# A change to a kernel

A Trainium2 kernel in Tile for eight cores. Each change is traced through the code before it is run; then its result is given, and at the end why.

## The inputs

From the reference program:

~~~python
kernel_name = 'mk_conv_seq_d2_conv_nchw64_1021e3'
~~~

The reference program's inputs, by name, type and shape, before any split over the cores:

~~~text
x: bfloat16 [16, 64, 64, 64]
L0_conv_conv_w1: bfloat16 [64, 64, 3, 3]
L0_conv_conv_b1: bfloat16 [64]
L0_conv_conv_w2: bfloat16 [64, 64, 3, 3]
L0_conv_conv_b2: bfloat16 [64]
L0_conv_in_proj_w: bfloat16 [64, 256]
L0_conv_conv1d_w: bfloat16 [128, 1, 4]
L0_conv_conv1d_b: bfloat16 [128]
L0_conv_x_proj_w: bfloat16 [128, 36]
L0_conv_dt_proj_w: bfloat16 [4, 128]
L0_conv_dt_proj_b: bfloat16 [128]
L0_conv_A_log: bfloat16 [128, 16]
L0_conv_D: bfloat16 [128]
L0_conv_out_proj_w: bfloat16 [128, 64]
L1_conv_w_cam: bfloat16 [64, 64]
L1_conv_w_q: bfloat16 [32, 64]
L1_conv_w_k: bfloat16 [32, 64]
L1_conv_w_v: bfloat16 [64, 64]
L1_conv_w_bn: bfloat16 [64, 128]
~~~

## The kernel

This version passes the check below. Parts that the changes do not touch are left out, as marked.

~~~python
import concourse.bass as bass
import concourse.tile as tile
from concourse import mybir
from concourse.masks import make_identity
F32 = mybir.dt.float32
I32 = mybir.dt.int32
BF = mybir.dt.bfloat16
AF = mybir.ActivationFunctionType
ALU = mybir.AluOpType
AX = mybir.AxisListType
T = 1024
CHUNKS = (((0, 1024), (1024, 1024), (2048, 1024), (3072, 1024)),
          ((0, 1024), (1024, 1024), (2048, 1024), (3072, 512), (3584, 512)))
NS = 16
PIECES = (((0, 8),), ((0, 4), (4, 6), (6, 8)))
def input_shard_spec():
    return {"x": (("core_a", "core_b", "hbm"), None, None, None)}
def kernel(tc, ins, outs):
    nc = tc.nc
    out = outs[0]
    with tc.sbuf_pool(name="sb", bufs=1) as sb, tc.psum_pool(name="ps", bufs=1) as ps:
        K(tc, nc, ins, out, sb, ps).run()
class Im:
    pass
class InOrder:
    def __init__(self, tc, eng):
        self.tc, self.eng = tc, eng
    def __getattr__(self, name):
        f = getattr(self.eng, name)
        def g(*a, **k):
            return self.tc.keep_in_program_order(f(*a, **k))
        return g
class Engines:
    def __init__(self, tc, nc):
        self.dram_tensor = nc.dram_tensor
        for e in ("tensor", "vector", "scalar", "gpsimd", "sync"):
            setattr(self, e, InOrder(tc, getattr(nc, e)))
class K:
    def __init__(self, tc, nc, ins, out, sb, ps):
        self.tc, self.nc, self.ins, self.out, self.sb, self.ps = tc, Engines(tc, nc), ins, out, sb, ps
        self.raw = nc
        self.pw = {k[8:]: v for k, v in ins.items() if k.startswith("L0_conv_")}
        self.aw = {k[8:]: v for k, v in ins.items() if k.startswith("L1_conv_")}
        self.n = 0
    def t(self, shape, dt, tag, bufs=1):
        self.n += 1
        return (self.scan if tag in ("da", "dl") else self.sb).tile(shape, dt, name=f"{tag}_{self.n}", tag=tag, bufs=bufs)
    def big(self):
        self.n += 1
        return self.ps.tile([128, 1024], F32, name=f"big_{self.n}", tag="big", bufs=2)
    def yb(self):
        self.n += 1
        return self.ps.tile([128, 1024], F32, name=f"y_{self.n}", tag="y", bufs=1)
    def mm(self, shape=(128, 512), dt=F32):
        self.n += 1
        return self.ps.tile(list(shape), dt, name=f"m_{self.n}", tag="m", bufs=1)
    def av(self):
        self.n += 1
        return self.ps.tile([128, 512], F32, name=f"av_{self.n}", tag="av", bufs=1)
    def job(self, pe, evac, eng="v", first=True):
        self.mq[0 if first else 1].append((pe, evac, eng))
    def job_evac(self, eng="va"):
        if self.mp is not None and self.mp[2] in eng:
            ev, x, _ = self.mp
            self.mp = None
            ev(x)
            return True
        return False
    def job_start(self):
        if self.mp is None:
            for q in self.mq:
                if q:
                    pe, ev, e = q.pop(0)
                    self.mp = (ev, pe(), e)
                    return
    def later(self, d, f):
        assert d > 0
        self.misc.setdefault(self.hs + d, []).append(f)
    def run_misc(self):
        for f in self.misc.pop(self.hs, []):
            f()
        self.job_evac()
    def run(self):
        self.misc, self.hs = {}, 0
        scan_pool = self.tc.sbuf_pool(name="scan", bufs=1)
        self.scan = scan_pool.__enter__()
        self.hold, self.inflight, self.block = False, 0, False
        self.tail, self.sends, self.copies = False, [], []
        self.mq, self.mp = ([], []), None
        self.groups, self.units, self.cur_av, self.acc_ev = [], [], None, None
        self.t_dve = self.t_act = 0.0
        self.weights()
        self.conv_alloc()
        self.conv_weights(1)
        self.conv1(0, 16, True)
        self.conv1(16, 17, True)
        self.conv_weights(2)
        self.scan_weights()
        self.conv2(0, 16, True)
        im = [self.setup_image(0), self.setup_image(1)]
        self.pre([(im[0], 0)], [], True)
        steps = [(i, c, k) for i in range(2) for c in range(len(CHUNKS[i])) for k in range(NS // 2)]
        N = len(steps)
        def at(st, f):
            self.misc.setdefault(2 * st, []).append(f)
        at(-3, lambda: self.conv1(17, 33))
        at(0, lambda: self.conv2(16, 32))
        at(1, lambda: self.conv1(33, 49))
        at(3, self.attn_weights)
        at(2, lambda: self.pre([(im[0], 1)], [(im[0], 0), (im[0], 1)]))
        at(4, lambda: self.conv2(32, 48))
        at(5, lambda: self.conv1(49, 64))
        at(7, lambda: self.pre([(im[0], 2), (im[1], 2)], [(im[0], 2), (im[1], 2)]))
        at(9, lambda: self.conv2(48, 64))
        at(15, lambda: self.pre([(im[0], 3), (im[1], 3)], [(im[0], 3), (im[1], 3)]))
        at(23, lambda: self.pre([(im[1], 0), (im[1], 1)], [(im[1], 0), (im[1], 1)]))
        self.S = {}
        for s in range(-3, N + 2):
            if s + 3 < N:
                i, c, k = steps[s + 3]
                self.loads(s + 3, im[i], c, k)
            if 0 <= s + 2 < N:
                self.da(s + 2)
            for d in (1, 2):
                if 0 <= s + d < N and (s + d) % 4 == 3 == 2 * d - 1 or 0 <= s + d < N and d == 1 and (s + d) % 4 != 3:
                    self.dbu(s + d)
            for m in range(2):
                self.hs = 2 * s + m
                if 0 <= s < N:
                    self.scan1(s, m)
                self.run_misc()
                if 0 <= s < N:
                    f = self.S[s].n / T
                    self.fill((3.0 if s < 46 else 3.8) * f, 1.04 * f)
                self.job_start()
                while self.sends:
                    self.sends.pop(0)()
            if 0 <= s < N:
                self.hc(s)
            if 2 <= s <= N + 1:
                self.sums(s - 2)
                i, c, k = steps[s - 2]
                if k == NS // 2 - 1:
                    self.later(2, lambda i=i, c=c: self.post(im[i], c))
        for f in self.copies:
            f()
        scan_pool.__exit__(None, None, None)
        recv_pool = self.tc.sbuf_pool(name="recv", bufs=1)
        self.recv = recv_pool.__enter__()
        self.tail, self.nb = True, 0
        while self.misc or self.work() or self.mp or any(self.mq):
            self.hs += 1
            self.run_misc()
            if self.work():
                self.unit()
            self.job_start()
            while self.sends:
                self.sends.pop(0)()
        recv_pool.__exit__(None, None, None)
    def fill(self, dve, act):
        self.t_dve += dve
        self.t_act += act
        while self.work() and not self.block and self.t_act + 0.9 <= self.t_dve:
            self.unit()
            self.t_act += 0.9
            if not self.job_evac("a"):
                self.job_start()
        if not self.work():
            self.t_act = max(self.t_act, self.t_dve)
    def weights(self):
# ... lines 171 to 174 left out
        for k in (1, 2):
            wb = t([128, 128, 9], BF, "h", 4)
            nc.vector.memset(wb[0:64, 64:128, :], 0.0)
            nc.vector.memset(wb[64:128, 0:64, :], 0.0)
            b0 = t([128, 1], BF, f"cb{k}b")
            self.wb.append((wb, b0))
        def conv_dma(k):
            wb, b0 = self.wb[k - 1]
            for im in range(2):
                (nc.scalar, nc.sync)[im].dma_start(
                    out=wb[64 * im:64 * im + 64, 64 * im:64 * im + 64, :].rearrange("p a b -> p (a b)"),
                    in_=pw[f"conv_w{k}"].rearrange("o i a b -> o (i a b)"))
            for im in range(2):
                nc.scalar.dma_start(out=b0[64 * im:64 * im + 64, :], in_=pw[f"conv_b{k}"][:].unsqueeze(1))
        conv_dma(1)
        nc.sync.dma_start(out=self.xin[:, 0:18, :], in_=xf[:, 0:18, :])
        conv_dma(2)
        D = self.D = {}
        def load(name, shape):
            if name not in D:
                D[name] = t(shape, BF, *{"c1": ("fw", 2), "wj": ("res", 2)}.get(name, (name,)))
            return nc.sync.dma_start
        for im in range(2):
            load("win", [128, 256])(out=D["win"][64 * im:64 * im + 64, :], in_=pw["in_proj_w"][:, :])
# ... lines 199 to 207 left out
        for r0, r1 in ((18, 34), (34, 64)):
            nc.sync.dma_start(out=self.xin[:, r0:r1, :], in_=xf[:, r0:r1, :])
        load("wq", [32, 64])(out=D["wq"][:], in_=aw["w_q"][:, :])
        load("wk", [32, 64])(out=D["wk"][:], in_=aw["w_k"][:, :])
# ... lines 212 to 214 left out
        for im in range(2):
            load("wo", [128, 2, 64])(out=D["wo"][:, im, :], in_=pw["out_proj_w"][:, :])
        self.wo = D["wo"]
        idf = t([128, 128], F32, "idf")
        make_identity(self.raw, idf[:])
        idb = t([128, 128], BF, "idb")
        nc.vector.tensor_copy(idb[:], idf[:])
        self.idf, self.idb = idf, idb
    def conv_weights(self, k):
        nc, t = self.nc, self.t
        wb, b0 = self.wb[k - 1]
        wt = t([128, 9, 128], BF, f"cwt{k}")
        for n0, n1, tag in ((0, 5, "m"), (5, 9, "av")):
            p = self.ps.tile([128, 5, 128], BF, name=f"cwp{k}{n0}", tag=tag, bufs=1)
            for j in range(n0, n1):
                self.nc.tensor.transpose(p[:, j - n0, :], wb[:, :, j], self.idb[:])
            nc.vector.tensor_copy(wt[:, n0:n1, :], p[:, 0:n1 - n0, :])
        self.cw.append(wt)
        b1 = t([128, 1], F32, f"cb{k}f")
        nc.vector.tensor_copy(b1[:], b0[:])
        b2 = t([128, 1], F32, f"cb{k}s")
        nc.vector.tensor_scalar(b2[:], b1[:], 0.01, None, ALU.mult)
        self.cbs.append(b2)
        self.cb.append(b1)
    def scan_weights(self):
        nc, t, D = self.nc, self.t, self.D
        idf, idb = self.idf, self.idb
        self.win, self.xp = D["win"], D["xp"]
        p = self.mm((4, 128), BF)
        nc.tensor.transpose(p[:], self.xp[:, 0:4], idb[:])
        xpT = t([4, 128], BF, "xpT")
        nc.vector.tensor_copy(xpT[:], p[:])
        p = self.mm((128, 128))
        nc.tensor.matmul(p[:], xpT[:], D["dtw"][:], start=True, stop=True)
        self.wdt = t([128, 128], BF, "wdt")
        nc.vector.tensor_copy(self.wdt[:], p[:])
        wj = t([128, 4, 128], BF, "res", 2)
        for j in range(4):
            nc.vector.tensor_tensor(wj[:, j, :], self.win[:, 0:128], D["c1"][:, :, j], ALU.mult)
        self.wj = wj
        def vec(key):
            b1 = t([128, 1], F32, key + "f")
            nc.vector.tensor_copy(b1[:], D[key][:])
            return b1
        self.c1b = vec("conv1d_b")
        self.dtb = vec("dt_proj_b")
        Dv = vec("D")
        self.diagD = t([128, 128], BF, "diagD")
        nc.vector.tensor_scalar(self.diagD[:], idf[:], Dv[:], None, ALU.mult)
        i8 = t([128, 8], F32, "i8")
        nc.vector.tensor_reduce(i8[:], idf[:].rearrange("p (n d) -> p d n", d=8), axis=AX.X, op=ALU.add)
        self.sel = t([128, 4, 32], BF, "sel")
        nc.vector.memset(self.sel[:], 0.0)
        for r in range(4):
            nc.vector.tensor_copy(self.sel[:, r, 8 * r:8 * r + 8], i8[:])
        alf = t([128, NS], F32, "alf")
        nc.vector.tensor_scalar(alf[:], D["al"][:], 85.0, None, ALU.min)
        ae = t([128, NS], F32, "ae")
        nc.scalar.activation(ae[:], alf[:], AF.Exp)
        self.A = t([128, NS], F32, "A")
        nc.vector.tensor_scalar(self.A[:], ae[:], -1.0, None, ALU.mult)
    def attn_weights(self):
        nc, t, D = self.nc, self.t, self.D
        idf, idb = self.idf, self.idb
        p = self.mm((64, 64))
        nc.tensor.matmul(p[:], D["wq"][:], D["wk"][:], start=True, stop=True)
        self.gT = t([64, 2, 64], BF, "gT")
        nc.vector.tensor_copy(self.gT[:, 0, :], p[:])
        nc.vector.tensor_copy(self.gT[:, 1, :], p[:])
        ga = t([64, 64], F32, "gabs")
        g1 = t([64, 1], F32, "g1")
        nc.scalar.activation(ga[:], p[:], AF.Abs, accum_out=g1[:])
        p = self.mm((64, 64))
        nc.tensor.transpose(p[:], ga[:], idf[0:64, 0:64])
        g2 = t([64, 1], F32, "g2")
        nc.vector.tensor_reduce(g2[:], p[:], axis=AX.X, op=ALU.add)
        g3 = t([64, 1], F32, "g3")
        nc.vector.tensor_scalar(g3[:], g1[:], g2[:], 0.5, ALU.add, ALU.mult)
        self.gb = t([64, 128], F32, "gb")
        nc.vector.tensor_copy(self.gb[:], g3[:].to_broadcast([64, 128]))
        self.wvc = t([64, 128], BF, "wvc")
        p = self.mm((64, 64), BF)
        nc.tensor.transpose(p[:], D["wcam"][:], idb[0:64, 0:64])
        nc.vector.tensor_copy(self.wvc[:, 64:128], p[:])
        p = self.mm((128, 64), BF)
        nc.tensor.transpose(p[:], D["wbn"][:], idb[0:64, 0:64])
        self.wbnT = t([128, 64], BF, "wbnT")
        nc.vector.tensor_copy(self.wbnT[:], p[:])
        p = self.mm((64, 64))
        nc.tensor.matmul(p[:], D["wv"][64:128, :], self.wbnT[64:128, :], start=True, stop=True)
        nc.vector.tensor_copy(self.wvc[:, 0:64], p[:])
    def conv_alloc(self):
        self.y1 = self.t([128, 64, 64], BF, "vT", 2)
        self.y2 = self.t([128, 64, 64], BF, "xk", 2)
    def conv1(self, r0, r1, first=False):
        self.conv(self.xin, self.y1, 0, r0, r1, first)
    def conv2(self, r0, r1, first=False):
        self.conv(self.y1, self.y2, 1, r0, r1, first)
    def conv(self, src, dst, k, row0, row1, first):
        nc, t = self.nc, self.t
        taps = [(1, 1)] + [(a, b) for a in range(3) for b in range(3) if (a, b) != (1, 1)]
        p = self.big()
        for r0 in range(row0, row1, 8):
            r1 = min(r0 + 8, row1)
            off = 64 * (r0 - row0)
            po = p[:, off:off + 64 * (r1 - r0)].rearrange("p (r w) -> p r w", w=64)
            for q, (dy, dx) in enumerate(taps):
                lo = max(r0, 1 - dy)
                hi = min(r1, 65 - dy)
                wl, wh = max(0, 1 - dx), min(64, 65 - dx)
                self.nc.tensor.matmul(
                    po[:, lo - r0:hi - r0, wl:wh], self.cw[k][:, dy * 3 + dx, :],
                    src[:, lo + dy - 1:hi + dy - 1, wl + dx - 1:wh + dx - 1],
                    start=(q == 0), stop=(q == 8))
        if first:
            self.conv_evac(dst, k, row0, row1, p, first)
        else:
            self.later(1, lambda: self.conv_evac(dst, k, row0, row1, p, first))
    def conv_evac(self, dst, k, row0, row1, p, first):
        nc = self.nc
        x = p[:, 0:64 * (row1 - row0)]
        y = dst[:, row0:row1, :].rearrange("p r w -> p (r w)")
        if first:
            lo = self.t([128, T], F32, "qp", 2)
            nc.scalar.activation(lo[:, 0:64 * (row1 - row0)], x, AF.Identity, bias=self.cbs[k][:], scale=0.01)
            nc.vector.scalar_tensor_tensor(y, x, self.cb[k][:], lo[:, 0:64 * (row1 - row0)], ALU.add, ALU.max)
        else:
            nc.scalar.activation(y, x, AF.Identity, bias=self.cb[k][:])
            def leak():
                z = self.t([128, T], BF, "x1", 1)[:, 0:64 * (row1 - row0)]
                nc.vector.tensor_scalar(z, y, 0.01, None, ALU.mult)
                nc.vector.tensor_tensor(y, y, z, ALU.max)
            self.later(2, leak)
            self.t_act += 1.0
    def setup_image(self, i):
        t = self.t
        im = Im()
        im.i = i
        im.u, im.zs, im.dr, im.acc = {}, {}, {}, {}
        im.xk = None
        im.carry = t([128, NS], BF, "carry", 2)
        im.xm = im.res = im.mc = None
        im.done, im.stored, im.mine = [], [], {}
        return im
    def pre(self, us_of, zs_of, first=False):
        nc, t = self.nc, self.t
        H = (slice(0, 512), slice(512, 1024))
        us = {}
        self.flush()
        def store(im, name, c, src, rows, eng=nc.scalar):
            d = nc.dram_tensor(f"{name}_{im.i}_{c}", [rows, T], BF)
            im.dr.setdefault(c, {})[name] = d
            if first:
                eng.dma_start(out=d[:, :], in_=src)
            else:
                self.later(2, lambda: nc.sync.dma_start(out=d[:, :], in_=src))
        def project(group, w, taps):
            ps = [self.big() for _ in group]
            for q in range(2):
                for n, j in enumerate(taps):
                    for (im, c), p in zip(group, ps):
# ... lines 376 to 380 left out
                        nc.tensor.matmul(p[:, 512 * q + lo - s0:512 * q + 512], w(pt, j), y[:, lo - sh:s0 + 512 - sh],
                                         start=(n == 0), stop=(n == len(taps) - 1))
            return ps
        pu = project(us_of, lambda pt, j: self.wj[pt, j, :], (3, 2, 1, 0))
        def rest():
            for (im, c), p in zip(us_of, pu):
                us[im.i, c] = t([128, T], BF, "u", 2)
                nc.scalar.activation(us[im.i, c][:], p[:], AF.Silu, bias=self.c1b[:])
            for (im, c), p in zip(zs_of, project(zs_of, lambda pt, j: self.win[pt, 128:256], (3,))):
                z = t([128, T], BF, "zs", 2)
                nc.scalar.activation(z[:], p[:], AF.Silu)
                store(im, "zs", c, z[:], 128)
            for im, c in us_of:
# ... lines 394 to 396 left out
                for q in range(2):
                    nc.tensor.matmul(p[:, H[q]], self.wdt[:], u[:, H[q]], start=True, stop=True)
                nc.scalar.activation(de[:], p[:], AF.Softplus, bias=self.dtb[:])
                store(im, "de", c, de[:], 128)
                du = t([128, T], BF, "du", 2)
                eng = nc.vector if first else nc.gpsimd
                eng.tensor_tensor(du[:], de[:], u[:], ALU.mult)
                store(im, "du", c, du[:], 128, nc.sync)
            bcs = t([64, T], BF, "bcs", 2)
            p = self.big()
            for q in range(2):
                for n, (im, c) in enumerate(us_of):
                    nc.tensor.matmul(p[32 * n:32 * n + 32, H[q]], self.xp[:, 4:36], us[im.i, c][:, H[q]], start=True,
                                     stop=True, tile_position=(0, 32 * n))
            m = 32 * len(us_of)
            nc.scalar.activation(bcs[0:m, :], p[0:m, :], AF.Copy)
# ... lines 413 to 415 left out
            self.t_act += 2 * len(us_of) + len(zs_of) + 0.9 + 3.9
            self.block = False
        if first:
            rest()
        else:
            self.block = True
            self.later(1, rest)
# ... lines 423 to 425 left out
        self.S[s] = o
        t0, n = CHUNKS[im.i][c]
        o.im, o.c, o.k, o.n = im, c, k, n
# ... lines 429 to 440 left out
        o.dl = t([128, 2, T], BF, "dl", 3)
        o.db = t([128, 2, T], BF, "db", 4)
# ... lines 443 to 452 left out
        o.br, o.cr = im.br, im.cr
    def dbu(self, s):
        o = self.S[s]
        n = o.n
        eng = self.nc.gpsimd if s % 4 == 3 else self.nc.vector
        eng.tensor_tensor(o.db[:, :, 0:n], o.db[:, :, 0:n], o.br[:, 0:n].unsqueeze(1).to_broadcast([128, 2, n]),
                          ALU.mult)
    def da(self, s):
        o = self.S[s]
        o.da = []
        for m in range(2):
            g = 4 * (2 * (o.k % 2) + m) + o.k // 2
            d = self.t([128, T], F32, "da", 6)
            self.nc.scalar.activation(d[:, 0:o.n], o.dl[:, m, 0:o.n], AF.Exp, scale=self.A[:, g:g + 1])
            o.da.append(d)
    def scan1(self, s, m):
        nc = self.nc
        o = self.S[s]
        if m == 0:
            o.h = self.t([128, 2, T], BF, "h", 4)
        g = 2 * o.k + m
        init = 0.0 if o.c == 0 else o.im.carry[:, g:g + 1]
        nc.vector.tensor_tensor_scan(o.h[:, m, 0:o.n], o.da[m][:, 0:o.n], o.db[:, m, 0:o.n], init, ALU.mult, ALU.add)
    def hc(self, s):
        nc = self.nc
        o = self.S[s]
        n = o.n
        if o.c < len(CHUNKS[o.im.i]) - 1:
            nc.gpsimd.tensor_copy(o.im.carry[:, 2 * o.k:2 * o.k + 2].unsqueeze(2), o.h[:, :, n - 1:n])
        nc.gpsimd.tensor_tensor(o.h[:, :, 0:n], o.h[:, :, 0:n], o.cr[:, 0:n].unsqueeze(1).to_broadcast([128, 2, n]),
                                ALU.mult)
# ... lines 484 to 486 left out
        im, c = o.im, o.c
# ... lines 488 to 499 left out
    def post(self, im, c):
# ... lines 501 to 504 left out
        H = (slice(0, 512), slice(512, 1024))
# ... lines 506 to 508 left out
        x1 = t([128, T], BF, "x1", 1)
# ... lines 510 to 514 left out
        def out_proj(q):
            def pe():
                p = self.mm()
                self.nc.tensor.matmul(p[:], self.wo[:].rearrange("p a b -> p (a b)"), yg[:, H[q]], start=True, stop=True)
                return p
            def evac(p):
                self.evac(im, x1[:, H[q]], p[:])
                if q == nq - 1:
                    self.later(2 if im.i == 0 else 1, bound)
            self.job(pe, evac, eng)
        def bound():
# ... lines 526 to 532 left out
            if c == 0:
                im.x1d = nc.dram_tensor(f"x1_{im.i}", [64, 4096], BF)
            nc.sync.dma_start(out=im.x1d[:, sl], in_=x1[0:64, 0:n])
            x2 = t([64, 1], F32, "x2", 2)
            nc.vector.tensor_tensor(x2[:], xm[:], xm[:], ALU.mult)
            def pe():
                p = self.mm((128, 1))
                self.nc.tensor.matmul(p[:], self.gb[:], x2[:], start=True, stop=True)
                return p
            def evac(p):
                s = t([128, 1], F32, "s", 2)
                nc.vector.tensor_scalar(s[:], p[:], 30.0, None, ALU.is_le)
                im.s = s
                nc.vector.tensor_scalar(im.xk[:, sl], x1[:, 0:n], s[:], None, ALU.mult)
                for q in range(nq):
                    qproj(q)
                for h in range(nq):
                    values(h)
                if t0 + n == 4096:
                    self.fallback(im)
            self.later(1, lambda: self.job(pe, evac))
        def qproj(q):
            def pe():
                p = self.mm()
                self.nc.tensor.matmul(p[:], self.gT[:].rearrange("p a b -> p (a b)"), x1[0:64, H[q]], start=True, stop=True)
                return p
            def evac(p):
                dst = im.qp[:, t0 + 512 * q:t0 + 512 * q + 512]
                if im.i == 0:
                    self.nc.scalar.activation(dst, p[:], AF.Copy, scale=im.s[:])
                    self.t_act += 0.5
                else:
                    nc.vector.tensor_scalar(dst, p[:], im.s[:], None, ALU.mult)
            self.job(pe, evac, eng)
        def values(h):
            m0 = t0 // 128 + 4 * h
            def pe():
                p = self.mm()
                for q in range(4):
                    m = m0 + q
                    self.nc.tensor.matmul(p[:, 128 * q:128 * q + 128], im.xk[0:64, 128 * m:128 * m + 128], self.wvc[:],
                             start=True, stop=True)
                return p
            def evac(p):
                dst = im.vT[:, m0:m0 + 4, :].rearrange("p a (b e) -> p a b e", b=3)[:, :, 0:3:2, :]
                self.evac(im, dst, p[:].rearrange("p (a b e) -> p a b e", a=4, b=2))
                if h == nq - 1:
                    self.extend(im, c)
# ... lines 581 to 583 left out
    def evac(self, im, dst, src):
        if im.i == 0:
            self.nc.scalar.activation(dst, src, AF.Copy)
            self.t_act += 0.5
        else:
            self.nc.vector.tensor_copy(dst, src)
    def extend(self, im, c):
        t0, n = CHUNKS[im.i][c]
        k1 = (t0 + n) // 128
        pending = {g[1]: g for g in self.groups if g[0] is im}
        for qb in range(k1 // 4):
            if qb in pending:
                pending[qb][3] = k1
            else:
                self.groups.append([im, qb, 0 if qb >= t0 // 512 else t0 // 128, k1])
        if k1 == 32:
            self.groups.sort(key=lambda g: (g[0].i, g[1]) if g[0] is im else (g[0].i, 0))
    def work(self):
        return self.units or self.groups
    def peek(self, j):
        while len(self.units) <= j and self.groups:
            im, qb, m0, m1 = self.groups.pop(0)
            self.units += [[im, qb, m, m == m0, m == m1 - 2, None] for m in range(m0, m1, 2)]
        return self.units[j] if j < len(self.units) else None
    def energy(self, u):
        if u is None or u[5] is not None:
            return
        im, qb, m = u[0:3]
        if self.tail:
            self.nb += 1
        u[5] = p = self.yb() if self.tail and self.nb % 3 == 0 else self.big()
        self.inflight += 1
        for g in range(2):
            self.nc.tensor.matmul(p[:, 512 * g:512 * g + 512],
                                  im.xk[64 * g:64 * g + 64, 128 * (m + g):128 * (m + g) + 128],
                                  im.qp[64 * g:64 * g + 64, 512 * qb:512 * qb + 512], start=True, stop=True)
    def unit(self):
        nc, t = self.nc, self.t
        u = self.peek(0)
        im, qb, m, first, end, _ = u
# ... lines 624 to 645 left out
        if end:
            def ev():
                a = t([128, 512], F32, "acc", 9)
                old = im.acc.get(qb)
                r = a[:].bitcast(BF)[:, 0:512] if m == 30 else a[:]
                def close():
                    im.acc[qb] = a
                    if m == 30:
                        im.done.append(qb)
                        if im.mc is not None:
                            self.finals(im)
# ... lines 657 to 662 left out
                else:
                    nc.scalar.activation(r if old is None else a[:], po[:], AF.Copy)
                    self.t_act += 0.48
                    def add():
                        if old is not None:
                            nc.gpsimd.tensor_tensor(r, a[:], old[:], ALU.add)
                        close()
# ... lines 670 to 672 left out
            else:
                self.acc_ev = ev
    def channel(self, im):
        nc, t = self.nc, self.t
        e0 = t([64, 64], F32, "ce0", 2)
        e = t([64, 64], F32, "ce", 2)
        sm = t([64, 1], F32, "csm", 2)
        nm = t([64, 1], F32, "cnm", 2)
        def energy():
            p = self.mm((64, 64))
            for m in range(32):
                self.nc.tensor.matmul(p[:], im.vT[:, m, 128:192], im.vT[:, m, 128:192], start=(m == 0), stop=(m == 31))
            return p
        def rowmax(p):
            mx = t([64, 1], F32, "cmx", 2)
            nc.vector.tensor_copy(e0[:], p[:])
            nc.vector.tensor_reduce(mx[:], e0[:], axis=AX.X, op=ALU.max)
            nc.vector.tensor_scalar(nm[:], mx[:], -1.0, None, ALU.mult)
            self.later(2, lambda: self.nc.scalar.activation(e[:], e0[:], AF.Exp, bias=nm[:], accum_out=sm[:]))
            self.later(3, normalise)
        def normalise():
            r = t([64, 1], F32, "crc", 2)
            nc.vector.reciprocal(r[:], sm[:])
            at = t([64, 64], BF, "cat", 2)
            nc.vector.tensor_scalar(at[:], e[:], r[:], None, ALU.mult)
            def pe():
                p = self.mm((64, 64))
                self.nc.tensor.matmul(p[:], at[:], self.wbnT[0:64, :], start=True, stop=True)
                return p
            def evac(p):
                im.mc = t([64, 64], BF, "mc", 2)
                nc.vector.tensor_copy(im.mc[:], p[:])
                self.finals(im)
            self.later(1, lambda: self.job(pe, evac))
        self.job(energy, rowmax)
    def finals(self, im):
        done, im.done = im.done, []
        for n, qb in enumerate(done):
            self.later(n + 1, lambda qb=qb: self.final(im, qb))
    def final(self, im, qb):
        nc, t = self.nc, self.t
        a = im.acc[qb][:].bitcast(BF)
        w = [None]
        def pe0():
            p = self.mm((128, 4, 128), BF)
            for j in range(4):
                nc.tensor.transpose(p[:, j, :], a[:, 128 * j:128 * j + 128], self.idb[:])
            return p
        def evac0(p):
            r = t([128, 4], F32, "fr", 2)
            nc.vector.reciprocal(r[:], p[:, :, 64])
            w[0] = t([128, 4, 64], BF, "fw", 2)
            nc.vector.tensor_tensor(w[0][:], p[:, :, 0:64], r[:].unsqueeze(2).to_broadcast([128, 4, 64]), ALU.mult)
            self.later(1, lambda: self.job(pe1, evac1))
        def pe1():
            pf = self.mm((64, 512))
            qs = slice(512 * qb, 512 * qb + 512)
            nc.tensor.matmul(pf[:], im.mc[:], im.xk[0:64, qs], start=True, stop=False)
            for j in range(4):
                nc.tensor.matmul(pf[:, 128 * j:128 * j + 128], w[0][:, j, :], self.idb[:], start=False, stop=(j == 3))
            return pf
        def evac1(pf):
            qs = slice(512 * qb, 512 * qb + 512)
            b0, b1 = [p for p in PIECES[im.i] if p[0] <= qb < p[1]][0]
            if im.i == 0:
                res = t([64, 512], BF, "res", 2)[:]
                if (b0, b1) not in im.mine:
                    im.mine[b0, b1] = nc.dram_tensor(f"mine_{im.i}_{b0}", [64, 512 * (b1 - b0)], BF)
            else:
                h = (b1 - b0) // 2
                if (b0, b1) not in im.mine:
                    self.n += 1
                    im.mine[b0, b1] = self.recv.tile([128, 512 * h], BF, name=f"mine_{b0}", tag=f"mine_{b0}", bufs=1)
                half, c0 = (qb - b0) // h, 512 * ((qb - b0) % h)
                res = im.mine[b0, b1][64 * half:64 * half + 64, c0:c0 + 512]
            nc.vector.scalar_tensor_tensor(res, pf[:], im.s[0:64, :], im.xk[0:64, qs], ALU.mult, ALU.add)
            if im.i == 0:
                nc.sync.dma_start(out=im.mine[b0, b1][:, 512 * (qb - b0):512 * (qb - b0) + 512], in_=res)
            im.stored.append(qb)
            if all(q in im.stored for q in range(b0, b1)):
                self.sends.append(lambda: self.send(im, b0, b1))
        self.job(pe0, evac0, first=False)
    def send(self, im, b0, b1):
        nc = self.raw
        from concourse.kernels.custom_comms.mesh import tile_mesh_allgather_device
        mine = im.mine[b0, b1]
        groups = [list(range(8))]
        o = self.out.rearrange("(r i) c h w -> r i c (h w)", i=2)[:, im.i, :, 512 * b0:512 * b1]
        w = 512 * (b1 - b0)
        if im.i == 0:
            ev = nc.dram_tensor(f"every_{im.i}_{b0}", [8, 64, w], BF)
            tile_mesh_allgather_device(self.tc, ev[:, :, :], mine[:, :], replica_groups=groups)
            for r in range(8):
                self.copies.append(lambda r=r: self.nc.gpsimd.dma_start(out=o[r], in_=ev[r]))
        else:
            ev = self.recv.tile([128, 8, w // 2], BF, name=f"every_{b0}", tag=f"every_{b0}", bufs=1)
            tile_mesh_allgather_device(self.tc, ev[:], mine[:], "R p f -> S p R f", replica_groups=groups)
            for h in range(2):
                (nc.sync, nc.gpsimd)[h].dma_start(
                    out=o[:, :, w // 2 * h:w // 2 * h + w // 2].rearrange("r c f -> c r f"), in_=ev[64 * h:64 * h + 64, :, :])
    def flush(self):
        self.hold = True
        while self.inflight:
            self.unit()
            self.t_act += 0.9
        self.hold = False
    def fallback(self, im):
        tc, nc, t = self.tc, self.raw, self.t
        si = t([1, 1], I32, "si", 2)
        self.nc.vector.tensor_copy(si[:], im.s[0:1, :])
        def load():
            im.safe = nc.values_load(si[:], min_val=0, max_val=1)
        def branch():
            self.flush()
            if self.mp is not None:
                self.job_evac()
            with tc.If(im.safe < 1):
                self.true_max(im)
            self.later(1, lambda: self.channel(im))
        self.later(2, load)
        self.later(4, branch)
    def true_max(self, im):
        tc, nc, t = self.tc, self.raw, self.t
        X = [t([64, 1024], BF, ("u", "zs")[b // 2], 2) for b in range(4)]
        for b in range(4):
            nc.sync.dma_start(out=X[b][:], in_=im.x1d[:, 1024 * b:1024 * b + 1024])
        vS = [t([128, 16, 64], BF, "de", 2) for _ in range(2)]
        cS = [t([128, 16, 64], BF, "bcs", 2) for _ in range(2)]
        for m in range(32):
            if m % 4 == 0:
                p = self.mm()
            nc.tensor.matmul(p[:, 128 * (m % 4):128 * (m % 4) + 128], X[m // 8][:, 128 * (m % 8):128 * (m % 8) + 128],
                             self.wvc[:], start=True, stop=True)
            if m % 4 == 3:
                pv = p[:].rearrange("p (a e) -> p a e", a=4)
                ms = slice(m % 16 - 3, m % 16 + 1)
                nc.vector.tensor_copy(vS[m // 16][:, ms, :], pv[:, :, 0:64])
                nc.vector.tensor_copy(cS[m // 16][:, ms, :], pv[:, :, 64:128])
        p = self.mm((64, 64))
        for m in range(32):
            nc.tensor.matmul(p[:], cS[m // 16][:, m % 16, :], cS[m // 16][:, m % 16, :], start=(m == 0), stop=(m == 31))
        mx = t([64, 1], F32, "cmx", 2)
        nc.vector.tensor_reduce(mx[:], p[:], axis=AX.X, op=ALU.max)
        nm = t([64, 1], F32, "cnm", 2)
        nc.vector.tensor_scalar(nm[:], mx[:], -1.0, None, ALU.mult)
        e = t([64, 64], F32, "ce", 2)
        sm = t([64, 1], F32, "csm", 2)
        nc.scalar.activation(e[:], p[:], AF.Exp, bias=nm[:], accum_out=sm[:])
        r = t([64, 1], F32, "crc", 2)
        nc.vector.reciprocal(r[:], sm[:])
        at = t([64, 64], BF, "cat", 2)
        nc.vector.tensor_scalar(at[:], e[:], r[:], None, ALU.mult)
        p = self.mm((64, 64))
        nc.tensor.matmul(p[:], at[:], self.wbnT[0:64, :], start=True, stop=True)
        mc = t([64, 64], BF, "smc")
        nc.vector.tensor_copy(mc[:], p[:])
        qs = t([64, 128], BF, "sq")
        mx4 = t([128, 4], F32, "smx")
        nmx = t([128, 1], F32, "snm")
# ... lines 832 to 835 left out
        P = t([128, 1024], BF, "P", 3)
        PT = t([128, 8, 128], BF, "P", 3)
        for b in range(4):
            with tc.For_i(0, 1024, 128) as i:
                xq = X[b][:, bass.ds(i, 128)]
                p = self.mm((64, 128))
                nc.tensor.matmul(p[:], self.gT[:, 0, :], xq, start=True, stop=True)
                nc.vector.tensor_copy(qs[:], p[:])
                def energy(mb):
                    p = self.big()
                    for h in range(2):
                        nc.tensor.matmul(p[:, 512 * h:512 * h + 512], qs[:], X[mb][:, 512 * h:512 * h + 512],
                                         start=True, stop=True)
                    return p
                for mb in range(4):
                    p = energy(mb)
                    nc.vector.tensor_reduce(mx4[:, mb:mb + 1], p[:], axis=AX.X, op=ALU.max)
                nc.vector.tensor_reduce(nmx[:], mx4[:], axis=AX.X, op=ALU.max)
                nc.vector.tensor_scalar(nmx[:], nmx[:], -1.0, None, ALU.mult)
# ... lines 855 to 878 left out
~~~

## The check

Each version is built for the chip and then run in the instruction-level simulator with its race detector on. The run must end, and the outputs must be finite and agree with the reference within bounds. A version can fail by a data race, a semaphore race, a deadlock, NaN or inf, wrong values, a read of memory that it has not written, or a refusal by the build. The simulator fills memory that was never written with NaN and refuses most reads of bytes that still belong to an earlier tile. Tile gives a tile its slot at its first write; tiles of one tag take their slots in the order in which the code first writes them, while other ready work may be reordered; a deadlock over slots is found when the kernel is built.

## Change 1, to the kernel above

~~~diff
--- before.py
+++ after.py
@@ -12,7 +12,7 @@
 CHUNKS = (((0, 1024), (1024, 1024), (2048, 1024), (3072, 1024)),
           ((0, 1024), (1024, 1024), (2048, 1024), (3072, 512), (3584, 512)))
 NS = 16
-PIECES = (((0, 8),), ((0, 4), (4, 6), (6, 8)))
+PIECES = ((0, 4), (4, 6), (6, 8))
 def input_shard_spec():
     return {"x": (("core_a", "core_b", "hbm"), None, None, None)}
 def kernel(tc, ins, outs):
@@ -44,7 +44,7 @@
         self.n = 0
     def t(self, shape, dt, tag, bufs=1):
         self.n += 1
-        return (self.scan if tag in ("da", "dl") else self.sb).tile(shape, dt, name=f"{tag}_{self.n}", tag=tag, bufs=bufs)
+        return (self.scan if tag in ("da", "dl", "db", "h", "br", "cr") else self.sb).tile(shape, dt, name=f"{tag}_{self.n}", tag=tag, bufs=bufs)
     def big(self):
         self.n += 1
         return self.ps.tile([128, 1024], F32, name=f"big_{self.n}", tag="big", bufs=2)
@@ -85,7 +85,7 @@
         scan_pool = self.tc.sbuf_pool(name="scan", bufs=1)
         self.scan = scan_pool.__enter__()
         self.hold, self.inflight, self.block = False, 0, False
-        self.tail, self.sends, self.copies = False, [], []
+        self.tail, self.sends = False, []
         self.mq, self.mp = ([], []), None
         self.groups, self.units, self.cur_av, self.acc_ev = [], [], None, None
         self.t_dve = self.t_act = 0.0
@@ -97,21 +97,21 @@
         self.conv_weights(2)
         self.scan_weights()
         self.conv2(0, 16, True)
-        im = [self.setup_image(0), self.setup_image(1)]
+        im = self.im = [self.setup_image(0), self.setup_image(1)]
         self.pre([(im[0], 0)], [], True)
         steps = [(i, c, k) for i in range(2) for c in range(len(CHUNKS[i])) for k in range(NS // 2)]
         N = len(steps)
         def at(st, f):
             self.misc.setdefault(2 * st, []).append(f)
         at(-3, lambda: self.conv1(17, 33))
+        at(-2, self.attn_weights)
         at(0, lambda: self.conv2(16, 32))
-        at(1, lambda: self.conv1(33, 49))
-        at(3, self.attn_weights)
         at(2, lambda: self.pre([(im[0], 1)], [(im[0], 0), (im[0], 1)]))
-        at(4, lambda: self.conv2(32, 48))
-        at(5, lambda: self.conv1(49, 64))
+        at(3, lambda: self.conv1(33, 49))
+        at(5, lambda: self.conv2(32, 48))
         at(7, lambda: self.pre([(im[0], 2), (im[1], 2)], [(im[0], 2), (im[1], 2)]))
-        at(9, lambda: self.conv2(48, 64))
+        at(9, lambda: self.conv1(49, 64))
+        at(12, lambda: self.conv2(48, 64))
         at(15, lambda: self.pre([(im[0], 3), (im[1], 3)], [(im[0], 3), (im[1], 3)]))
         at(23, lambda: self.pre([(im[1], 0), (im[1], 1)], [(im[1], 0), (im[1], 1)]))
         self.S = {}
@@ -142,8 +142,6 @@
                 i, c, k = steps[s - 2]
                 if k == NS // 2 - 1:
                     self.later(2, lambda i=i, c=c: self.post(im[i], c))
-        for f in self.copies:
-            f()
         scan_pool.__exit__(None, None, None)
         recv_pool = self.tc.sbuf_pool(name="recv", bufs=1)
         self.recv = recv_pool.__enter__()
@@ -276,33 +274,37 @@
     def attn_weights(self):
         nc, t, D = self.nc, self.t, self.D
         idf, idb = self.idf, self.idb
-        p = self.mm((64, 64))
-        nc.tensor.matmul(p[:], D["wq"][:], D["wk"][:], start=True, stop=True)
         self.gT = t([64, 2, 64], BF, "gT")
-        nc.vector.tensor_copy(self.gT[:, 0, :], p[:])
-        nc.vector.tensor_copy(self.gT[:, 1, :], p[:])
+        self.gb = t([64, 128], F32, "gb")
+        self.wvc = t([64, 128], BF, "wvc")
+        self.wbnT = t([128, 64], BF, "wbnT")
         ga = t([64, 64], F32, "gabs")
         g1 = t([64, 1], F32, "g1")
-        nc.scalar.activation(ga[:], p[:], AF.Abs, accum_out=g1[:])
-        p = self.mm((64, 64))
-        nc.tensor.transpose(p[:], ga[:], idf[0:64, 0:64])
-        g2 = t([64, 1], F32, "g2")
-        nc.vector.tensor_reduce(g2[:], p[:], axis=AX.X, op=ALU.add)
-        g3 = t([64, 1], F32, "g3")
-        nc.vector.tensor_scalar(g3[:], g1[:], g2[:], 0.5, ALU.add, ALU.mult)
-        self.gb = t([64, 128], F32, "gb")
-        nc.vector.tensor_copy(self.gb[:], g3[:].to_broadcast([64, 128]))
-        self.wvc = t([64, 128], BF, "wvc")
-        p = self.mm((64, 64), BF)
-        nc.tensor.transpose(p[:], D["wcam"][:], idb[0:64, 0:64])
-        nc.vector.tensor_copy(self.wvc[:, 64:128], p[:])
-        p = self.mm((128, 64), BF)
-        nc.tensor.transpose(p[:], D["wbn"][:], idb[0:64, 0:64])
-        self.wbnT = t([128, 64], BF, "wbnT")
-        nc.vector.tensor_copy(self.wbnT[:], p[:])
-        p = self.mm((64, 64))
-        nc.tensor.matmul(p[:], D["wv"][64:128, :], self.wbnT[64:128, :], start=True, stop=True)
-        nc.vector.tensor_copy(self.wvc[:, 0:64], p[:])
+        def mm(shape, dt, f):
+            def pe():
+                p = self.mm(shape, dt)
+                f(p)
+                return p
+            return pe
+        def evac_g(p):
+            nc.vector.tensor_copy(self.gT[:, 0, :], p[:])
+            nc.vector.tensor_copy(self.gT[:, 1, :], p[:])
+            nc.scalar.activation(ga[:], p[:], AF.Abs, accum_out=g1[:])
+        def evac_b(p):
+            g2 = t([64, 1], F32, "g2")
+            nc.vector.tensor_reduce(g2[:], p[:], axis=AX.X, op=ALU.add)
+            g3 = t([64, 1], F32, "g3")
+            nc.vector.tensor_scalar(g3[:], g1[:], g2[:], 0.5, ALU.add, ALU.mult)
+            nc.vector.tensor_copy(self.gb[:], g3[:].to_broadcast([64, 128]))
+        self.job(mm((64, 64), F32, lambda p: nc.tensor.matmul(p[:], D["wq"][:], D["wk"][:], start=True, stop=True)), evac_g)
+        self.job(mm((64, 64), BF, lambda p: nc.tensor.transpose(p[:], D["wcam"][:], idb[0:64, 0:64])),
+                 lambda p: nc.vector.tensor_copy(self.wvc[:, 64:128], p[:]))
+        self.job(mm((64, 64), F32, lambda p: nc.tensor.transpose(p[:], ga[:], idf[0:64, 0:64])), evac_b)
+        self.job(mm((128, 64), BF, lambda p: nc.tensor.transpose(p[:], D["wbn"][:], idb[0:64, 0:64])),
+                 lambda p: nc.vector.tensor_copy(self.wbnT[:], p[:]))
+        self.job(mm((64, 64), F32, lambda p: nc.tensor.matmul(p[:], D["wv"][64:128, :], self.wbnT[64:128, :], start=True,
+                                                              stop=True)),
+                 lambda p: nc.vector.tensor_copy(self.wvc[:, 0:64], p[:]))
     def conv_alloc(self):
         self.y1 = self.t([128, 64, 64], BF, "vT", 2)
         self.y2 = self.t([128, 64, 64], BF, "xk", 2)
@@ -313,6 +315,8 @@
     def conv(self, src, dst, k, row0, row1, first):
         nc, t = self.nc, self.t
         taps = [(1, 1)] + [(a, b) for a in range(3) for b in range(3) if (a, b) != (1, 1)]
+        self.flush()
+        self.block = True
         p = self.big()
         for r0 in range(row0, row1, 8):
             r1 = min(r0 + 8, row1)
@@ -332,6 +336,7 @@
             self.later(1, lambda: self.conv_evac(dst, k, row0, row1, p, first))
     def conv_evac(self, dst, k, row0, row1, p, first):
         nc = self.nc
+        self.block = False
         x = p[:, 0:64 * (row1 - row0)]
         y = dst[:, row0:row1, :].rearrange("p r w -> p (r w)")
         if first:
@@ -341,7 +346,7 @@
         else:
             nc.scalar.activation(y, x, AF.Identity, bias=self.cb[k][:])
             def leak():
-                z = self.t([128, T], BF, "x1", 1)[:, 0:64 * (row1 - row0)]
+                z = self.t([128, T], BF, "P", 3)[:, 0:64 * (row1 - row0)]
                 nc.vector.tensor_scalar(z, y, 0.01, None, ALU.mult)
                 nc.vector.tensor_tensor(y, y, z, ALU.max)
             self.later(2, leak)
@@ -354,7 +359,8 @@
         im.xk = None
         im.carry = t([128, NS], BF, "carry", 2)
         im.xm = im.res = im.mc = None
-        im.done, im.stored, im.mine = [], [], {}
+        im.done, im.stored, im.piece = [], [], {}
+        im.mine = self.nc.dram_tensor(f"mine_{i}", [64, 4096], BF)
         return im
     def pre(self, us_of, zs_of, first=False):
         nc, t = self.nc, self.t
@@ -733,43 +739,39 @@
             return pf
         def evac1(pf):
             qs = slice(512 * qb, 512 * qb + 512)
-            b0, b1 = [p for p in PIECES[im.i] if p[0] <= qb < p[1]][0]
             if im.i == 0:
                 res = t([64, 512], BF, "res", 2)[:]
-                if (b0, b1) not in im.mine:
-                    im.mine[b0, b1] = nc.dram_tensor(f"mine_{im.i}_{b0}", [64, 512 * (b1 - b0)], BF)
-            else:
-                h = (b1 - b0) // 2
-                if (b0, b1) not in im.mine:
-                    self.n += 1
-                    im.mine[b0, b1] = self.recv.tile([128, 512 * h], BF, name=f"mine_{b0}", tag=f"mine_{b0}", bufs=1)
-                half, c0 = (qb - b0) // h, 512 * ((qb - b0) % h)
-                res = im.mine[b0, b1][64 * half:64 * half + 64, c0:c0 + 512]
-            nc.vector.scalar_tensor_tensor(res, pf[:], im.s[0:64, :], im.xk[0:64, qs], ALU.mult, ALU.add)
-            if im.i == 0:
-                nc.sync.dma_start(out=im.mine[b0, b1][:, 512 * (qb - b0):512 * (qb - b0) + 512], in_=res)
+                nc.vector.scalar_tensor_tensor(res, pf[:], im.s[0:64, :], im.xk[0:64, qs], ALU.mult, ALU.add)
+                nc.sync.dma_start(out=im.mine[:, qs], in_=res)
+                return
+            b0, b1 = [p for p in PIECES if p[0] <= qb < p[1]][0]
+            h = (b1 - b0) // 2
+            half, c0 = (qb - b0) // h, 512 * ((qb - b0) % h)
+            mine = im.piece.setdefault(b0, self.recv_tile([128, 512 * h], f"mine_{b0}") if b0 not in im.piece else None)
+            nc.vector.scalar_tensor_tensor(mine[64 * half:64 * half + 64, c0:c0 + 512], pf[:], im.s[0:64, :],
+                                           im.xk[0:64, qs], ALU.mult, ALU.add)
             im.stored.append(qb)
             if all(q in im.stored for q in range(b0, b1)):
-                self.sends.append(lambda: self.send(im, b0, b1))
+                self.sends.append(lambda: self.send(im, b0, b1, mine))
         self.job(pe0, evac0, first=False)
-    def send(self, im, b0, b1):
+    def recv_tile(self, shape, name):
+        return self.recv.tile(shape, BF, name=name, tag=name, bufs=1)
+    def send(self, im, b0, b1, mine):
         nc = self.raw
         from concourse.kernels.custom_comms.mesh import tile_mesh_allgather_device
-        mine = im.mine[b0, b1]
-        groups = [list(range(8))]
         o = self.out.rearrange("(r i) c h w -> r i c (h w)", i=2)[:, im.i, :, 512 * b0:512 * b1]
-        w = 512 * (b1 - b0)
-        if im.i == 0:
-            ev = nc.dram_tensor(f"every_{im.i}_{b0}", [8, 64, w], BF)
-            tile_mesh_allgather_device(self.tc, ev[:, :, :], mine[:, :], replica_groups=groups)
-            for r in range(8):
-                self.copies.append(lambda r=r: self.nc.gpsimd.dma_start(out=o[r], in_=ev[r]))
-        else:
-            ev = self.recv.tile([128, 8, w // 2], BF, name=f"every_{b0}", tag=f"every_{b0}", bufs=1)
-            tile_mesh_allgather_device(self.tc, ev[:], mine[:], "R p f -> S p R f", replica_groups=groups)
-            for h in range(2):
-                (nc.sync, nc.gpsimd)[h].dma_start(
-                    out=o[:, :, w // 2 * h:w // 2 * h + w // 2].rearrange("r c f -> c r f"), in_=ev[64 * h:64 * h + 64, :, :])
+        h = 256 * (b1 - b0)
+        ev = self.recv_tile([128, 8, h], f"every_{im.i}_{b0}")
+        tile_mesh_allgather_device(self.tc, ev[:], mine[:], "R p f -> S p R f", replica_groups=[list(range(8))])
+        for n in range(2):
+            (nc.sync, nc.gpsimd)[n].dma_start(out=o[:, :, h * n:h * n + h].rearrange("r c f -> c r f"),
+                                              in_=ev[64 * n:64 * n + 64, :, :])
+    def send_first(self):
+        im = self.im[0]
+        mine = self.recv_tile([128, 2048], "mine_first")
+        for n in range(2):
+            self.raw.sync.dma_start(out=mine[64 * n:64 * n + 64, :], in_=im.mine[:, 2048 * n:2048 * n + 2048])
+        self.send(im, 0, 8, mine)
     def flush(self):
         self.hold = True
         while self.inflight:
@@ -778,16 +780,29 @@
         self.hold = False
     def fallback(self, im):
         tc, nc, t = self.tc, self.raw, self.t
-        si = t([1, 1], I32, "si", 2)
-        self.nc.vector.tensor_copy(si[:], im.s[0:1, :])
+        if im.i == 0:
+            self.later(1, lambda: self.channel(im))
+            return
+        s = t([1, 3], F32, "sall")
+        si = t([1, 3], I32, "si")
+        for i in range(2):
+            self.nc.vector.tensor_copy(s[:, i:i + 1], self.im[i].s[0:1, :])
+        self.nc.vector.tensor_tensor(s[:, 2:3], s[:, 0:1], s[:, 1:2], ALU.mult)
+        self.nc.vector.tensor_copy(si[:], s[:])
+        v = []
         def load():
-            im.safe = nc.values_load(si[:], min_val=0, max_val=1)
+            v.extend(nc.values_load(si[:, i:i + 1], min_val=0, max_val=1) for i in (2, 0, 1))
         def branch():
             self.flush()
             if self.mp is not None:
                 self.job_evac()
-            with tc.If(im.safe < 1):
-                self.true_max(im)
+            with tc.If(v[0] < 1):
+                for i in range(2):
+                    with tc.If(v[1 + i] < 1):
+                        self.true_max(self.im[i])
+                        if i == 0:
+                            nc.sync.dma_start(out=self.im[0].mine[:, :], in_=self.im[0].xk[0:64, :])
+            self.sends.append(self.send_first)
             self.later(1, lambda: self.channel(im))
         self.later(2, load)
         self.later(4, branch)
~~~

### Trace

1. The diff in order.
- `PIECES` becomes flat, for image 1 only.
- `t()` sends tags `db`, `h`, `br`, `cr` to the scan pool as well as `da`, `dl`.
- `self.copies` and its loop go; `self.im` is kept.
- `attn_weights` moves to step -2 and becomes five jobs on PSUM tag `m`; the late conv calls move to steps 3, 5, 9 and 12.
- `conv` flushes and sets `block`, and `conv_evac` clears it; `leak` takes its scratch from tag `P` (3) instead of `x1` (1).
- `im.mine` is one DRAM tensor [64, 4096] per image, and `im.piece` holds SBUF pieces.
- `evac1`, `send`, `recv_tile` and `send_first` send image 0 from SBUF in the tail.
- `fallback` does nothing but start `channel` for image 0; image 1 tests both flags, with nested `If` blocks.

2. Does the new conv schedule still write rows before they are read? A call at half step h evacuates at h+1 and leaks at h+3. `conv1(33,49)` at step 3 is h=6, leak 9; `conv2(32,48)` at step 5 is h=10 and reads y1 rows 31 to 48. `conv1(49,64)` at h=18 leaks at 21; `conv2(48,64)` starts at 24. `conv2(32,48)` leaks at 13 and `pre` of chunk 2 is at 14. `conv2(48,64)` leaks at 27 and `pre` of chunk 3 is at 30. Early ones: `conv1(17,33)` at -6 leaks at -3, before 0; `conv2(16,32)` leaks at 3, before 4. All rows are final before use.

3. Can `block` stick, or `big` run out? Convs stand at steps -3, 0, 3, 5, 9, 12 and `pre` at 2, 7, 15, 23. Each sets `block` at h and clears it at h+1, and no two share a half step. Before a conv, `while self.inflight: self.unit()` empties the units, so its `big` tile has a slot. The first convs call `flush` with `inflight` 0, set before `weights()`. Closed.

4. Is `P` safe for the leak scratch? z is 128x1024 bf16, 2048 bytes, and is written and read at once. The three leaks before half step 21 precede any `post`; those at 21 and 27 may meet live exp tiles of `unit`. The body of `unit` is left out, but a third slot beyond a lag of up to two units frees on already issued reads. The old `x1` slot would by 27 meet `post` of image 0 chunk 0, which starts at 21; the new tag avoids that. `y1` keeps one `vT` slot and image 0's `vT` takes the other; image 1's comes after half step 80.

5. Do the attention weights exist when used? Five jobs are queued at half step -4, one per half step: the order is g, wcam, transpose of `ga`, wbn, wv. `evac_g` writes `ga` before job three's `pe()` is issued, since `job_start` acts only when `self.mp is None`. Job five reads `wbnT` after job four's evacuation. They finish near half step 2; the first `post` is at 21. The PSUM tiles are single and each has its evacuation issued before the next. The operands are the earlier ones. Closed.

6. Space. The scan pool gains db 4x4096 and h 4x4096 bytes: with da 6x4096 and dl 3x4096 that is 17x4096 = 69632, plus `br` and `cr`, at 2048 bytes each at the least if they are [128, T]: 73728. recv holds pieces 2048+1024+1024, everys 16384+8192+8192, `mine_first` 4096 and `every_0_0` 8x2048x2 = 32768: 73728. So recv fits the scan region, and the rest of sb shrank by what moved. The shapes of `br` and `cr` stand in left-out `loads`. `wb` in tag `h` is made after `self.scan` is entered.

7. Does any tail code use a moved tag after `scan_pool.__exit__`? `scan1`, `dbu` and `hc` stop at s < N, inside the loop. `true_max` as printed uses u, zs, de, bcs, P and small tags. `post`, `unit` and part of `true_max` are left out; the printed lines show no use.

8. Image 0's `channel` now starts at later(1). Can its energy read `vT` before the values are in? The bound evacuation queues two `qproj` and two `values` jobs, then calls `fallback`; `channel` appends `energy` half a step later to the same FIFO `mq[0]`. `job_start` takes one job and only after the previous evacuation, so both `values` evacuations precede `energy`. Closed by `q.pop(0)`.

9. Image 0's `s` now stays live until image 1's `fallback`. Tag `s` has 2 slots and image 1 writes five more. Is this a cycle? Image 0's last s holds one slot; the other must serve all five. Each is read by the `xk` scaling and the `qproj` evacuations of its own chunk, issued before the next chunk's bound, 16 half steps later. Slots come from a free pool, so the retained tile does not have to be replaced in turn. Had slots gone strictly in rotation, image 1's second s would wait for a read that comes later in vector order; that remains the chief doubt. The `xk` slots are y2 / image 1 and image 0, so image 0's `xk` also survives to the branch.

10. Is `im[0].mine` fully written before `send_first`? The read is queued in image 1's branch. Image 1's last `post` is at half step 2N+5 = 149, with N = 72, so this is in the tail, where `recv` exists. Image 0's last `post` is near half step 69; of its 128 units about 56 plus a backlog remain. At roughly two per full half step they take some 30 to 40, and eight finals of two jobs follow well before 149. Its groups precede image 1's in the list. The DMAs to `im.mine[:, qs]` cover qb 0 to 7, all 4096 columns, and the DRAM read depends on them through Tile's tracking. Completion, not queue order, matters: the Trainium skill's DMA page says two DMAs on one queue are not ordered, and here Tile's semaphore orders them.

11. Flags: `s[:, 2:3]` is the product, `si` is loaded in order (2, 0, 1), so v[0] is the product and v[1+i] image i. All three columns are written first. When the product is 1 both bodies are skipped. With flag 0 for image 0, s is 0 and `xk` zero, so the finals stay finite and the block then overwrites `mine` from `xk`; the final writes of `true_max` are left out.

12. `send_first` layout: partitions 64n.. hold columns 2048n.., `h = 256*8 = 2048`, and `o[:, :, h*n:h*n+h]` matches. Pieces: b0=0, b1=4, h=2, qb=3 gives half 1, c0 512; `h` in `send` is 1024 elements, matching [128, 1024]. PSUM `pf` and SBUF operands go to the vector engine, which is legal. Image 1's finals need m == 30 after k1 = 32, hence the tail. The sends run in the loop's `while self.sends`. The DRAM tensor `mine_0` shares its name with the tile `mine_0`; whether the builder objects is not shown.

13. Weighing. No certain fault was found. The riskiest new access is the late read of image 0's `s`; the free pool with per-chunk release closes it, with slot deadlock as the likeliest alternative, then a build refusal over a tag or a name. The forecast is a pass with moderate confidence.

Verdict before the run: it passes the check (chance of passing: 64 in 100).

### Result

The version passed the check.

## Why change 1 passed

A near version deadlocked:

~~~text
concourse.bass_interp.DeadlockException: Deadlock detected!
Tile m_214_944 (needed by I-945, InstMatmult from kernel.py::31) is waiting for a slot of tag 'm' of pool 'ps' (bufs=1); all of that tag's slots are held by m_211_935.
Tile x1_212_938 (needed by I-939, InstTensorScalarPtr from kernel.py::31) is waiting for a slot of tag 'x1' of pool 'sb' (bufs=1); all of that tag's slots are held by x1_183_830.
Tile db_224_983 (needed by I-986, InstDMACopy from kernel.py::31) is waiting for a slot of tag 'db' of pool 'scan' (bufs=4); all of that tag's slots are held by db_190_847, db_197_873, db_205_918, db_216_953.
[cut]
~~~

From that version to this one:

~~~diff
--- before.py
+++ after.py
@@ -347,5 +347,5 @@
             nc.scalar.activation(y, x, AF.Identity, bias=self.cb[k][:])
             def leak():
-                z = self.t([128, T], BF, "x1", 1)[:, 0:64 * (row1 - row0)]
+                z = self.t([128, T], BF, "P", 3)[:, 0:64 * (row1 - row0)]
                 nc.vector.tensor_scalar(z, y, 0.01, None, ALU.mult)
                 nc.vector.tensor_tensor(y, y, z, ALU.max)
~~~

The place most likely to break is `leak`. The change moves `conv2(48,64)` to step 12: convolution at half step 24, evacuation at 25, leak at 27. Image 0's first `post` runs at 21, and its `x1` tile takes the only slot at its first write, soon after. `bound` follows at about 25, and its `x2` product starts at 26.

In the near version the leak's z also wants tag `x1`. `run_misc` runs the leak at 27 before `job_evac`, so on the Vector engine, kept in program order, z precedes the evacuation that writes `s` and scales `x1` into `xk`. That evacuation must free `m` before `qproj` can read `x1`.

The message fits: `x1_212_938` waits for `x1_183_830`, and `m_214_944` waits for `m_211_935`. Likely `m_211` is the `x2` product, `x1_212` is z and `m_214` is `qproj`; the name counter leaves 213 for `s`. The `db` wait is likely downstream.

`z = self.t([128, T], BF, "P", 3)` cuts the cycle. The earlier kernel was safe with `x1`: its last leak, at 21, was queued before `post`.

The deciding rule, from the message and the code's `keep_in_program_order`: a tile's first write waits for a slot, and later writes on that queue wait behind it. The deadlock is found at build, so nothing of that version reaches a chip.

The trace in hindsight. The forecast was right, and step 4 decided it: the "old `x1` slot would by 27 meet `post`". Step 4's "three leaks before half step 21" is false: there are four, at -3, 3, 9 and 13. Its leaks "at 21 and 27 may meet live exp tiles" is false too: units need `extend`, which follows the `values` jobs, themselves queued only by the evacuation at about 27. Step 11's "`xk` zero" is too wide: each slice is scaled by its own chunk's `s`, while the flag comes from the last. The result settles the slot doubt of step 9 and the `mine_0` name doubt of step 12. Step 4's lag "of up to two units", step 6's `br` and `cr` sizes, step 7 and step 10's unit rate rest on left-out lines or guesses.

To carry over. When a change moves work later and that work takes scratch from a one-slot tag, place its first write against the live tile's last reader on the same in-order engine; a write queued before work which that reader needs deadlocks.
